# A change to a kernel

A Trainium2 kernel in raw Bass. Each change is traced through the code before it is run; then its result is given, and at the end why.

## The inputs

The reference program's inputs, by name, type and shape:

~~~text
x: float32 [12500, 64]
src: int32 [212500]
dst: int32 [212500]
edge_attr_64: float32 [212500, 64]
edge_weight: float32 [212500]
L0_gnn_Wf1: float32 [64, 64]
L0_gnn_bf1: float32 [64]
L0_gnn_Wf2: float32 [64, 64]
L0_gnn_bf2: float32 [64]
L0_gnn_Wl: float32 [64, 64]
L0_gnn_bl: float32 [64]
L0_gnn_gamma: float32 [64]
L0_gnn_beta: float32 [64]
L1_gnn_W1: float32 [64, 64]
L1_gnn_b1: float32 [64]
L1_gnn_W2: float32 [64, 64]
L1_gnn_b2: float32 [64]
~~~

## The kernel

This version passes the check below. Parts that the changes do not touch are left out, as marked.

~~~python
from contextlib import ExitStack
import concourse.bass as bass
from concourse import mybir
F32 = mybir.dt.float32
BF16 = mybir.dt.bfloat16
I32 = mybir.dt.int32
ALU = mybir.AluOpType
ACT = mybir.ActivationFunctionType
AX = mybir.AxisListType
P = 128
D = 64
T = 8
S = 4
TQ = 4
ROWS_Q = TQ * P
PARTS = 3
SHARE = 2
LOADS = 4
# ... lines 19 to 23 left out
RW = 3 * D + 4
RUN = 26
EXTRA = 30
LEVELS = 7
SW = 3 * D + 2
# ... lines 29 to 37 left out
def program(nc, n_nodes, n_edges, x, src, dst, dst_next, ew, rbf, w, out, wxh_rows, x1_rows, sorted_rows, q_block_row,
            seed_rows, rel_rows, region_rows, run_rows, key_rows, part_rows):
    NB, NBP, NG, NQ = sizes(n_nodes, n_edges)
# ... lines 41 to 50 left out
    with ctx:
# ... lines 52 to 85 left out
        HELD = 4 * TQ * D // 2
        buffers = max(S * T * (W + D) + S * T * D, (2 * LOADS + 2) * HELD + 2 * TQ * P + 8 * D)
# ... lines 88 to 90 left out
        def carve(layer, *shapes):
            at, found = 0, []
            for n, *dims in shapes:
                size = 1
                for d in dims:
                    size *= d
                names = "abc"[:len(dims)]
                for _ in range(n):
                    a = spaces[layer][:, at:at + size]
                    found.append(a.rearrange(f"p ({' '.join(names)}) -> p {' '.join(names)}",
                                             **dict(zip(names, dims))))
                    at += size
            assert at <= spaces[layer].shape[1]
            return found
        tmp_space = sb("tmp_space", [P, max(NBP * PARTS * D // 2, 4 * LOADS * TQ * W + 2 * LOADS * HELD)])
        tmp = tmp_space[:, 0:NBP * D].rearrange("p (b d) -> p b d", d=D)
        wxh = tmp_space[:, 0:NBP * PARTS * D // 2].bitcast(BF16).rearrange("p (b c d) -> p b c d", c=PARTS, d=D)
# ... lines 108 to 120 left out
        onehot_n = lambda u: onehot[u][:, :, :].rearrange("p t n -> p (t n)").rearrange("p (n t) -> p n t", t=T)
# ... lines 122 to 142 left out
        run = sb("run", [P, NB])
        base = sb("base", [P, NB])
# ... lines 145 to 154 left out
        f_s = sb("f_s", [P, T, D])
        iota_i = f_s.rearrange("p t d -> p (t d)")[:, 0:2 * P].bitcast(I32)
        rest = sb("rest", [P, T * D])
        q_rows = [tmp_space[:, u * 4 * TQ * W:(u + 1) * 4 * TQ * W].rearrange("p (q t w) -> p q t w", q=4, t=TQ)
# ... lines 159 to 174 left out
        sorted_i, local_i, near_i = (sb(f"{k}_i", [P, 1], I32) for k in ("sorted", "local", "near"))
# ... lines 176 to 179 left out
        FZ = (CAP - KEEP) // P * RW // 2
# ... lines 181 to 183 left out
        ps_t, ps_h, ps_f, ps_x = (a[:, k * T * D:(k + 1) * T * D] for a in (ps_th, ps_fx) for k in range(2))
        ps_rank = pb("ps_rank", [P, 512])
        ps_cnt = pb("ps_cnt", [P, 512])
        ps_agg = [pb(f"ps_agg{u}", [P, 512]) for u in range(2)]
        def count_of(i, j, back=0):
            return i * S + (S + 1 + j - back)
# ... lines 190 to 194 left out
            def step(ins):
                ins.then_inc(s, 1)
                n[0] += 1
                e.wait_ge(s, n[0])
# ... lines 199 to 208 left out
        def counting(layer, hi):
# ... lines 210 to 220 left out
            def vector(e):
# ... lines 222 to 228 left out
                with e.Fori(0, NG // (2 * HG)) as i:
                    for u in range(2):
                        e.wait_ge(c_mm[u], i + 1)
                        for n, of, to in ((NA, eighth, eighth_of), (8, place, place_of)):
                            tiles_ = of[:, bass.ds(i * (2 * HG * T) + u * HG * T, HG * T)]
                            last = e.tensor_tensor(
                                to[u][:, :, :, :],
                                tiles_.rearrange("p (g t) -> p g t", t=T).unsqueeze(2).broadcast_to([P, HG, n, T]),
                                iota[:, 0:n].unsqueeze(1).unsqueeze(3).broadcast_to([P, HG, n, T]), ALU.is_equal)
# ... lines 238 to 244 left out
                step(e.tensor_tensor(pair.rearrange("p (b t) -> p b t", t=T),
                                     ps_cnt[0:M, 0:8 * T].rearrange("p (b t) -> p b t", t=T),
# ... lines 247 to 249 left out
                step(e.tensor_tensor(spread.rearrange("p (a b) -> p a b", b=8),
                                     block_of.unsqueeze(2).broadcast_to([M, NA, 8]),
                                     at_block[:, None, :].broadcast_to([M, NA, 8]), ALU.mult))
                e.wait_ge(c_tot, 2)
                step(e.tensor_copy(cnt[0][:, :], ps_rank[:, 0:NB]))
# ... lines 255 to 267 left out
                step(e.tensor_tensor(
                    q_cmp[:, :, :], a[:, None, :].broadcast_to([P, QC, NB]),
                    q_num[:, :].unsqueeze(2).broadcast_to([P, QC, NB]), ALU.is_le))
                step(e.tensor_reduce(q_blk[:, :], q_cmp[:, :, :], AX.X, ALU.add))
                step(e.tensor_copy(q_blk_i[:, :], q_blk[:, :]))
                step(e.tensor_tensor(b[:, :], a[:, :], cnt[0][:, :], ALU.subtract))
                step(e.tensor_scalar(run[:, :], b[:, :], float(ROWS_Q), None, ALU.mult))
            n_spread = 6 + 4 + 5
            n_steps = n_spread + 6 + 2 * (NB - 1).bit_length() + 5
            def tensor(e):
                seed(e, *c_mm, n=1)
                counts = ps_cnt[0:NA * T, 0:8 * T]
# ... lines 280 to 290 left out
                e.matmul(ps_rank[:, 0:NBP], ones_f[0:NA * T, :], spread, start=True, stop=True).then_inc(c_tot, 1)
# ... lines 292 to 302 left out
        w_t, w_ev, w_f, w_b, w_add, w_hi, w_r1, w_mid, w_lo = (
            first(f"wxh_{k}") for k in ("t", "ev", "f", "b", "add", "hi", "r1", "mid", "lo"))
# ... lines 305 to 313 left out
        def set_up():
# ... lines 315 to 317 left out
            with nc.Block() as block:
                @block.gpsimd
                def _(e):
                    e.iota(iota_i, pattern=[[1, 2 * P]], base=0, channel_multiplier=0).then_inc(s_pool, 1)
                    e.iota(node_iota_i[:, :], pattern=[[P, 2]], base=0, channel_multiplier=1).then_inc(s_pool, 1)
                    e.iota(q_num_i[:, :], pattern=[[P, QC]], base=0, channel_multiplier=1).then_inc(s_pool, 1)
# ... lines 324 to 327 left out
                    for t in (ident, ident_b):
                        e.affine_select(out=t[:, :], in_=t[:, :], compare_op=ALU.not_equal, fill=1.0,
                                        base=0, pattern=[[-1, P]], channel_multiplier=1).then_inc(s_const, 1)
                    e.affine_select(out=shift[:, :], in_=shift[:, :], compare_op=ALU.not_equal, fill=1.0,
                                    base=EXTRA, pattern=[[-1, P]], channel_multiplier=1).then_inc(s_const, 1)
                    e.affine_select(out=tri[:, :], in_=ones[:, :], compare_op=ALU.is_gt, fill=0.0,
                                    base=0, pattern=[[1, P]], channel_multiplier=-1).then_inc(s_const, 1)
                    e.affine_select(out=before8[:, :, :], in_=before8[:, :, :], compare_op=ALU.is_gt, fill=0.0,
                                    base=0, pattern=[[1, T], [-1, T]], channel_multiplier=0).then_inc(s_const, 1)
# ... lines 337 to 340 left out
                def _(e):
# ... lines 342 to 348 left out
                    e.dma_start(region_rows[(NB - 1) * CAP:NB * CAP, :].rearrange("(p c k) w -> p c (k w)", p=P, k=FZ // (RW // 2)),
                                fill_zeros[:, None, :].broadcast_to([P, CAPT // (FZ // (RW // 2)), FZ])).then_inc(s_fill, 16)
# ... lines 351 to 358 left out
                def _(e):
                    for k, a in w.items():
                        e.dma_start(wts[k][:, :], a).then_inc(w_b, 16)
                    for c in range(NC):
                        e.wait_ge(r_t, c + 1)
                        e.copy(rel_t[:, c, :], ps_x[:, 0:P // 2].bitcast(BF16)).then_inc(r_ev, 1)
                    e.wait_ge(r_ev, NC)
                    e.dma_start(rel_rows.rearrange("(c t) p -> t c p", t=P), rel_t).then_inc(r_out, 16)
                    for g in range(GN):
                        e.wait_ge(w_t, g + 1)
                        e.wait_ge(w_f, g)
                        e.copy(in_t[:, :], ps_t[:, :]).then_inc(w_ev, 1)
                        for h in ((g - 1,) if g else ()) + ((g,) if g == GN - 1 else ()):
                            e.wait_ge(w_add, h + 1)
                            e.copy(wxh[:, h * T:(h + 1) * T, 0, :], wxh_f[:, h * T:(h + 1) * T, :]).then_inc(w_hi, 1)
                            e.wait_ge(w_r1, h + 1)
                            e.copy(wxh[:, h * T:(h + 1) * T, 1, :], f_s[:, :, :]).then_inc(w_mid, 1)
                    e.wait_ge(r_out, 16)
                @block.tensor
                def _(e):
# ... lines 379 to 392 left out
                    for c in range(NC):
                        e.wait_ge(r_ev, c)
                        e.transpose(ps_x[:, 0:P // 2].bitcast(BF16), rel[:, c * P:(c + 1) * P],
# ... lines 396 to 409 left out
                def _(e):
# ... lines 411 to 443 left out
                    step(e.tensor_tensor(spread, last, first, ALU.subtract))
# ... lines 445 to 452 left out
                    step(e.tensor_tensor(grouped(rel[:, 0:NT]), grouped(dst_f),
                                         first.unsqueeze(2).broadcast_to([P, NG, T]), ALU.subtract))
                    for g in range(GN):
# ... lines 456 to 461 left out
                        e.tensor_tensor(f_s[:, :, :], wxh_f[:, blocks, :], wxh[:, blocks, 0, :], ALU.subtract).then_inc(w_r1, 1)
                        e.wait_ge(w_mid, g + 1)
                        e.tensor_tensor(wxh[:, blocks, 2, :], f_s[:, :, :], wxh[:, blocks, 1, :],
                                        ALU.subtract).then_inc(w_lo, 1)
# ... lines 466 to 469 left out
                    step(e.tensor_copy(meta_f[:, :, 1], ew_s))
                    step(e.tensor_scalar(base_block[:, 0:NG], base_i[:, 0:NG], 7, None, ALU.logical_shift_right))
                    step(e.tensor_copy(spread, base_block[:, 0:NG]))
                    step(e.tensor_tensor(grouped(below), grouped(hi_d[:, :]),
                                         spread.unsqueeze(2).broadcast_to([P, NG, T]), ALU.subtract))
                    step(e.tensor_scalar(ind[:, :, 0], below, 0.5, None, ALU.is_lt))
                    step(e.tensor_scalar(ind[:, :, 1], below, 0.5, None, ALU.is_ge))
                    step(e.tensor_copy(block_iota[:, :, :], iota[:, 0:NB].unsqueeze(2).broadcast_to([P, NB, T])))
                    step(e.tensor_tensor(not_tri[:, :], ones[:, :], tri[:, :], ALU.subtract))
                    step(e.tensor_copy(iota_rep[:, :, :], iota[:, 1:P + 1].unsqueeze(2).broadcast_to([P, P, RUN])))
                    step(e.tensor_scalar(node_1, node_iota[:, 0:1], 1.0, None, ALU.add))
                    step(e.tensor_scalar(block_row, node_iota[:, 0:1], float(CAP), None, ALU.mult))
                    step(e.tensor_scalar(extra_row, node_iota[:, 0:1], float(EXTRA), float(RUN), ALU.is_lt, ALU.mult))
# ... lines 483 to 489 stand in the diff
            gate = only_if(flag_of(layer), False)
            with nc.Block() as block:
                @block.sync
                @gate
                def _(e):
                    for t, a in ((src_i, src), (dst_i, dst), (ew_s, ew)):
                        e.dma_start(t[:, :], a).then_inc(in_, 16)
                    e.wait_ge(in_, 48)
                    if layer:
                        e.dma_start(x1_rows.rearrange("(b p) d -> p b d", p=P), x1[:, 0:NB, :]).then_inc(x_, 16)
                        e.wait_ge(x_, 16)
                @block.vector
                @gate
# ... lines 503 to 513 left out
                def _(e):
                    if layer:
                        e.copy(agg[:, 0:NB, :], x1[:, 0:NB, :]).then_inc(u_, 1)
# ... lines 517 to 523 left out
        def messages(layer, hi, lo, idx, table):
            rows_, gathered_, rbf_ = (S, T, W), (S, T, D), (S, T * D)
            found = carve(layer, rows_, gathered_, rbf_)
            rows, gathered, rbf_s = found[0:S], found[S:2 * S], found[2 * S:3 * S]
# ... lines 528 to 530 left out
            gi, m, lo_w, oh, rk, bs, rn, ww, pr, pr2, c1, c2, c3, po, tr, ev, h1, si, f2, f1 = (
                shared_sem(f"m_{k}") for k in (
                    "gi", "m", "lo", "oh", "rk", "bs", "rn", "ww", "pr", "pr2", "c1", "c2", "c3", "po",
# ... lines 534 to 537 left out
            def sync(e):
                r = rbf.rearrange("(g p t) k -> g p (t k)", p=P, t=T)
                with e.Fori(0, passes) as i:
                    for j in range(S):
                        e.wait_ge(tr, count_of(i, j, S))
                        e.dma_start(rbf_s[j], r[bass.ds(i * S + j, 1), :, :].rearrange("g p n -> (g p) n")
                                    ).then_inc(ld[j], 16)
            def scalar(e):
                with e.Fori(0, passes) as i:
                    for j in range(S):
                        if layer == 0:
                            e.wait_ge(h1, count_of(i, j, 1))
                            e.wait_ge(tr, count_of(i, j))
                            e.copy(in_t[:, :], ps_t[:, :]).then_inc(ev, 1)
                        e.wait_ge(sc[j], i * (16 * T) + 16 * T)
                        e.copy(rows[j][:, :, D], lo[:, tiles(i, j)]).then_inc(lo_w, 1)
# ... lines 554 to 557 left out
                if layer == 0:
                    e.copy(agg[:, :, :], xs[:, :, :])
            def tensor(e):
                with e.Fori(0, passes) as i:
                    for j in range(S):
                        if layer == 0:
                            e.wait_ge(ld[j], i * 16 + 16)
                            e.wait_ge(ev, count_of(i, j, 1))
                            for t in range(T // 2):
                                last = e.transpose(ps_t[:, t * P:(t + 1) * P],
                                                   rbf_s[j][:, t * P:(t + 1) * P], ident[:, :])
# ... lines 569 to 571 left out
                        for t in range(T):
                            e.matmul(ps_rank[:, 0:NB], tri[:, :], onehot[j % 2][:, t, :],
                                     start=(t == 0), stop=(t == T - 1))
                        for t in range(T):
                            last = e.matmul(ps_cnt[:, 0:NB], ones[:, :], onehot[j % 2][:, t, :],
# ... lines 577 to 589 left out
            def vector(e):
                with e.Fori(0, passes) as i:
                    for j in range(S):
# ... lines 593 to 596 left out
                        e.wait_ge(ww, count_of(i, j, 2))
                        e.tensor_tensor(onehot[j % 2][:, :, :], hi[:, at].unsqueeze(2).broadcast_to([P, T, NB]),
                                        iota[:, None, 0:NB].broadcast_to([P, T, NB]), ALU.is_equal).then_inc(oh, 1)
                        e.wait_ge(c3, count_of(i, j, 1))
                        e.tensor_tensor(same[:, :, :], hi[:, at].unsqueeze(2).broadcast_to([P, T, T]),
                                        hi[:, at].unsqueeze(1).broadcast_to([P, T, T]), ALU.is_equal).then_inc(c1, 1)
# ... lines 603 to 607 left out
                        e.wait_ge(ww, count_of(i, j, 1))
                        e.wait_ge(rn, count_of(i, j, 1))
                        e.wait_ge(rk, count_of(i, j))
                        e.tensor_tensor(base[:, :], run[:, :], ps_rank[:, 0:NB], ALU.add).then_inc(bs, 1)
                        e.wait_ge(bs, count_of(i, j))
                        e.tensor_tensor(run[:, :], run[:, :], ps_cnt[:, 0:NB], ALU.add).then_inc(rn, 1)
                        e.wait_ge(pr, count_of(i, j, 1))
                        e.tensor_tensor(masked[:, :, :], onehot[j % 2][:, :, :],
                                        base[:, None, :].broadcast_to([P, T, NB]), ALU.mult).then_inc(ww, 1)
                        e.wait_ge(c3, count_of(i, j))
                        e.wait_ge(ww, count_of(i, j))
# ... lines 619 to 624 left out
                        if layer == 0:
                            e.wait_ge(m, count_of(i, j, 1))
                            e.wait_ge(f2, count_of(i, j))
                            e.tensor_tensor(f_s[:, :, :], ps_f[:, :].rearrange("p (t d) -> p t d", d=D),
# ... lines 629 to 632 left out
                        other = f_s[:, :, :] if layer == 0 else ew_s[:, at].unsqueeze(2).broadcast_to([P, T, D])
# ... lines 634 to 675 left out
            with nc.Block() as block:
                def part(seeds, body):
                    def run_(e):
                        seed(e, *seeds)
                        body(e)
                    return gate(run_)
                if layer == 0:
                    block.sync(part((), sync))
                block.scalar(part((ev, si, lo_w), scalar))
                block.tensor(part((rk, tr, h1, f2), tensor))
                block.vector(part((gi, oh, c1, c2, c3, bs, rn, ww, pr, pr2, po, f1, m), vector))
                block.gpsimd(part((), gpsimd))
        s_go = sem("s_go")
# ... lines 689 to 702 stand in the diff
            tr, ev, h1, si, f2, f1, xw, wi, oh, rk, c1, c2, c3, bs, ww, pr, pr2, po, m, hw, r1, mw, lw, me, ov, st, sd, ba = (
# ... lines 704 to 710 stand in the diff
            def after(body, i, j, by=1):
                body(i + (j + by) // S, (j + by) % S)
            with nc.Block() as block:
                @block.sync
                @cleared(1)
                @gate
                def _(e):
                    r = rbf.rearrange("(g p t) k -> g p (t k)", p=P, t=T)
                    q = rel_rows[0:NT, :].rearrange("(g t) p -> g (t p)", t=T)
                    with e.Fori(0, passes) as i:
                        for j in range(S):
                            e.wait_ge(tr, count_of(i, j, S))
                            e.dma_start(rbf_s[j], r[bass.ds(i * S + j, 1), :, :].rearrange("g p n -> (g p) n")
# ... lines 724 to 729 left out
                            e.dma_start(near[j], part_rows[bass.ds(first, P), :]).then_inc(nl[j], 16)
# ... lines 731 to 736 left out
                def _(e):
                    seed(e, ev, si, hw, mw, sd)
                    def which_side(i, j):
                        e.wait_ge(rk, count_of(i, j, 2))
                        e.copy(sides[j % 2], ind[:, tiles(i, j), :]).then_inc(sd, 1)
                    def inputs(i, j):
                        e.wait_ge(h1, count_of(i, j, 1))
                        e.wait_ge(tr, count_of(i, j))
                        e.copy(in_t[:, :], ps_t[:, :]).then_inc(ev, 1)
                    def hidden(i, j):
                        e.wait_ge(f2, count_of(i, j, 1))
                        e.wait_ge(h1, count_of(i, j))
                        e.activation(hid_t[:, :], ps_h[:, :], ACT.Silu, bias=wts["bf1"][:, 0:1]).then_inc(si, 1)
# ... lines 750 to 756 stand in the diff
                    def parts(i, j):
                        high_part(i, j)
                        middle_part(i, j)
                    for j in range(2):
                        which_side(0, j)
                        inputs(0, j)
                        hidden(0, j)
                    with e.Fori(0, passes - 1) as i:
                        for j in range(S):
                            parts(i, j)
                            after(which_side, i, j, 2)
                            after(inputs, i, j, 2)
                            after(hidden, i, j, 2)
# ... lines 770 to 775 left out
                @block.tensor
                @gate
                def _(e):
                    seed(e, rk, tr, h1, f2, xw)
                    e.matmul(ps_pairs[0:NB, 0:NBP], zeros[:, 0:NB], zeros[:, 0:NBP], start=True, stop=False).then_inc(f_zero, 1)
                    def inputs(i, j):
                        e.wait_ge(ld[j], i * 16 + 16)
                        e.wait_ge(ev, count_of(i, j, 1))
                        for t in range(T // 2):
                            last = e.transpose(ps_t[:, t * P:(t + 1) * P],
                                               rbf_s[j][:, t * P:(t + 1) * P], ident[:, :])
                        last.then_inc(tr, 1)
                    def hidden(i, j):
                        e.wait_ge(si, count_of(i, j, 1))
                        e.wait_ge(ev, count_of(i, j))
                        e.matmul(ps_h[:, :], wts["wf1"][:, :], in_t[:, :], start=True, stop=True).then_inc(h1, 1)
                    def blocks(i, j, b):
                        e.wait_ge(bs, count_of(i, j, 1))
                        for t in range(0, T, TQ):
                            e.matmul(counts, not_tri[:, :], onehot_n((j + 1) % 2)[:, :, t:t + TQ], start=(t == 0), stop=False)
                        e.wait_ge(oh, count_of(i, j))
                        for t in range(0, T, TQ):
                            e.matmul(counts, tri[:, :], onehot_n(j % 2)[:, :, t:t + TQ], start=False, stop=(t + TQ == T))
                        e.wait_ge(sd, count_of(i, j))
                        for t in range(T):
                            last = e.matmul(ps_pairs[0:NB, bass.ds(b, 2)], onehot_n(j % 2)[:, :, t], sides[j % 2][:, t, :],
                                            start=False, stop=False)
                        last.then_inc(rk, 1)
                    def nodes(i, j):
                        e.wait_ge(nl[j], i * 16 + 16)
                        e.wait_ge(m, count_of(i, j, 1))
                        e.wait_ge(wi, count_of(i, j))
                        for t in range(T):
                            for c in range(PARTS):
                                last = e.matmul(ps_x[:, t * D:(t + 1) * D], window_t[:, j % 2, t * P:(t + 1) * P],
                                                near[j][:, c * D:(c + 1) * D], start=(c == 0), stop=(c == PARTS - 1))
# ... lines 812 to 818 left out
                        last.then_inc(f2, 1)
                    def steady(i, j, ahead):
                        b = e.value_load(base_block[0:1, bass.ds(i * S + j, 1)], min_val=0, max_val=NB - 1)
                        blocks(i, j, b)
                        nodes(i, j)
                        if ahead:
                            after(inputs, i, j)
                        outputs(i, j)
                        if ahead:
                            after(hidden, i, j)
                    inputs(0, 0)
                    hidden(0, 0)
                    with e.Fori(0, passes - 1) as i:
                        for j in range(S):
                            steady(i, j, True)
                    for j in range(S):
                        steady(passes - 1, j, j + 1 < S)
                    e.wait_ge(bs, S * passes + S)
                    for t in range(0, T, TQ):
                        last = e.matmul(counts, not_tri[:, :], onehot_n((S - 1) % 2)[:, :, t:t + TQ],
                                        start=(t == 0), stop=(t + TQ == T))
                    last.then_inc(f_all, 1)
                    e.matmul(ps_pairs[0:NB, 0:NBP], zeros[:, 0:NB], zeros[:, 0:NBP], start=False, stop=True).then_inc(f_zero, 1)
                @block.vector
                @gate
                def _(e):
                    seed(e, oh, wi, c1, c2, c3, bs, ba, ww, pr, pr2, ov, st, po, f1, m, r1, lw, me)
                    def block_onehot(i, j):
                        e.wait_ge(rk, count_of(i, j, 1))
                        e.wait_ge(ww, count_of(i, j, 2))
                        e.tensor_tensor(onehot_n(j % 2), hi_s[:, tiles(i, j)].unsqueeze(1).broadcast_to([P, NB, T]),
                                        block_iota[:, :, :], ALU.is_equal).then_inc(oh, 1)
                    def node_window(i, j):
                        e.wait_ge(rl[j], i * 16 + 16)
# ... lines 853 to 855 left out
                    def earlier(i, j):
                        at = tiles(i, j)
                        e.wait_ge(c3, count_of(i, j, 1))
                        e.tensor_tensor(same[:, :, :], hi_s[:, at].unsqueeze(2).broadcast_to([P, T, T]),
                                        hi_s[:, at].unsqueeze(1).broadcast_to([P, T, T]), ALU.is_equal).then_inc(c1, 1)
                        e.wait_ge(sc[j], i * (16 * T) + 16 * T)
                        e.tensor_copy(rows_f[j][:, :, RW // 2 - 2:RW // 2], meta_f[:, at, :]).then_inc(me, 1)
                        e.wait_ge(c1, count_of(i, j))
                        e.tensor_tensor(same[:, :, :], same[:, :, :], before8[:, :, :], ALU.mult).then_inc(c2, 1)
                    def positions(i, j):
                        e.wait_ge(po, count_of(i, j, 1))
                        e.wait_ge(c2, count_of(i, j))
                        e.tensor_reduce(same8[:, :], same[:, :, :], AX.X, ALU.add).then_inc(c3, 1)
                        e.wait_ge(ww, count_of(i, j, 1))
                        e.wait_ge(rk, count_of(i, j))
                        e.wait_ge(ba, count_of(i, j, 1))
# ... lines 872 to 880 stand in the diff
                        e.tensor_reduce(rank8[:, :], masked_n.rearrange("p n t -> p t n"), AX.X, ALU.add).then_inc(pr, 1)
                        e.wait_ge(pr, count_of(i, j))
                        e.tensor_tensor(rank8[:, :], rank8[:, :], same8[:, :], ALU.add).then_inc(pr2, 1)
                        e.wait_ge(pr2, count_of(i, j))
                        e.tensor_scalar(over[:, :], rank8[:, :], CAP - 0.5, FAR, ALU.is_gt, ALU.mult).then_inc(ov, 1)
                        e.wait_ge(ov, count_of(i, j))
                        e.tensor_tensor(over[:, :], over[:, :], start_f[:, tiles(i, j)], ALU.add).then_inc(st, 1)
                        e.wait_ge(st, count_of(i, j))
                        e.tensor_tensor(pos[j][:, :], rank8[:, :], over[:, :], ALU.add).then_inc(po, 1)
                    def filters(i, j):
                        e.wait_ge(m, count_of(i, j, 1))
                        e.wait_ge(f2, count_of(i, j))
# ... lines 893 to 907 stand in the diff
                                        ALU.subtract).then_inc(lw, 1)
                    def steady(i, j):
                        products(i, j)
                        after(block_onehot, i, j)
                        after(node_window, i, j)
                        rest_part(i, j)
                        after(earlier, i, j)
# ... lines 915 to 920 stand in the diff
                    positions(0, 0)
                    filters(0, 0)
                    with e.Fori(0, passes - 1) as i:
                        for j in range(S):
                            steady(i, j)
                    for j in range(S - 1):
                        steady(passes - 1, j)
                    products(passes - 1, S - 1)
                    rest_part(passes - 1, S - 1)
                    low_part(passes - 1, S - 1)
# ... lines 931 to 937 stand in the diff
                    step(e.scalar_tensor_tensor(out=local_i[:, :], in0=low, scalar=float(KEEP) - 0.5, in1=flag_f,
                                                op0=ALU.is_gt, op1=ALU.mult))
                @block.gpsimd
                @gate
                def _(e):
                    for j in range(S):
                        e.dma_start(seed_rows[j:j + 1, :], zeros[0:1, 0:16]).then_inc(sc[j], 16 * T)
                    for j in range(S):
                        e.wait_ge(sc[j], 16 * T)
                    last_row = e.alloc_register("last_row")
                    e.reg_mov(last_row, NB * CAP - 1)
                    def scatter(i, j):
                        e.wait_ge(lw, count_of(i, j))
# ... lines 951 to 970 left out
        x1_parts = tmp_space[:, 0:NB * PARTS * D // 2].bitcast(BF16).rearrange("p (b c d) -> p b c d", c=PARTS, d=D)
        by_part = lambda ps: ps[:, 0:PARTS * D].rearrange("p (c d) -> p d c", c=PARTS)
        def region_sums():
            own = stage_sems(1)
            R = 4
            ring_f = [tmp_space[:, u * (CAPT * RW // 2):(u + 1) * (CAPT * RW // 2)] for u in range(R)]
            ring_b = [a.bitcast(BF16).rearrange("p (t w) -> p t w", w=RW) for a in ring_f]
            ring_t = [a.rearrange("p (t w) -> p t w", w=RW // 2) for a in ring_f]
# ... lines 979 to 990 left out
            ps_sum = [ps_t, ps_h, ps_f, ps_x]
            ps_table = ps_agg[1]
            ld = [own(f"b_ld{u}") for u in range(R)]
            kc, kd, oh, mm, red, ad, d_, tab, tot = (
                own(f"b_{k}") for k in ("kc", "kd", "oh", "mm", "red", "ad", "d", "tab", "tot"))
# ... lines 996 to 999 left out
            with nc.Block() as block:
# ... lines 1001 to 1012 left out
                def _(e):
                    for b in range(NB):
                        to = slice(b * CAPT, (b + 1) * CAPT)
                        e.wait_ge(ld[b % R], 16 * (b // R + 1))
                        e.copy(keys[:, :, to], ring_b[b % R][:, :, 3 * D:3 * D + 2].rearrange("p t k -> p k t")).then_inc(kc, 1)
                        e.copy(ew_k[:, to], ring_t[b % R][:, :, RW // 2 - 1]).then_inc(kd, 1)
                @block.tensor
                @gate
                def _(e):
                    for b in range(NB):
                        if b == STARTS - 2:
                            e.wait_ge(d_, n_counts)
                            e.matmul(ps_rank[0:NB, 0:NB], tri[0:NB, 0:NB], extras_b, start=True, stop=True)
                            e.matmul(ps_cnt[:, 0:NB], ones[0:NB, :], extras_b, start=True, stop=True).then_inc(tot, 1)
# ... lines 1027 to 1037 left out
                        for t in range(CAPT):
                            last = e.matmul(ps_sum[b % R][:, 0:PARTS * D], places[b % 2][:, :, t],
                                            ring_b[b % R][:, t, 0:PARTS * D], start=(t == 0), stop=(t == CAPT - 1))
# ... lines 1041 to 1043 left out
                def _(e):
                    step = stepper(e, d_)
                    e.memset(keys[:, :, NB * CAPT:KW], 0.0)
                    def counts():
# ... lines 1048 to 1055 left out
                        step(e.tensor_tensor(starts, a, pairs, ALU.subtract))
# ... lines 1057 to 1062 left out
                    def places_of_extras():
                        e.wait_ge(tot, 1)
                        step(e.tensor_copy(ranks, ps_rank[0:NB, 0:NB]))
                        step(e.tensor_reduce(high, ps_cnt[:, 0:NB], AX.X, ALU.max))
# ... lines 1067 to 1069 left out
                        step(e.tensor_tensor(chosen, places_, ranks.unsqueeze(2).broadcast_to([NB, NB, EXTRA]), ALU.is_ge))
                        step(e.tensor_tensor(not_past, places_, ends_.unsqueeze(2).broadcast_to([NB, NB, EXTRA]), ALU.is_lt))
# ... lines 1072 to 1075 left out
                        step(e.tensor_tensor(firsts[:, :, 0], starts, ranks, ALU.subtract))
                        step(e.tensor_tensor(firsts[:, :, 1], pairs, ranks, ALU.add))
                    def lists():
# ... lines 1079 to 1081 left out
                        step(e.tensor_scalar(base[:, :], listed[:, :, 1], extra_row, None, ALU.subtract))
                        step(e.tensor_tensor(valid, iota[:, None, 0:RUN].broadcast_to([P, NB, RUN]),
                                             base[:, :].unsqueeze(2).broadcast_to([P, NB, RUN]), ALU.is_lt))
# ... lines 1085 to 1109 left out
        def split_x1():
            own = stage_sems(1)
            size = -(-NB // 7)
            chunks = [slice(b, min(b + size, NB)) for b in range(0, NB, size)]
            h_, r_, m_, l_, kt, ke, kw = (own(f"p_{k}") for k in ("h", "r", "m", "l", "kt", "ke", "kw"))
# ... lines 1115 to 1118 left out
            with nc.Block() as block:
# ... lines 1120 to 1129 left out
                def _(e):
                    for k, (ps, a, b) in enumerate(halves):
                        e.wait_ge(kt, k + 1)
                        e.copy(across[:, a:b, :], ps[:, 0:(b - a) * (P // 2)].bitcast(BF16).rearrange("p (c q) -> p c q", q=P)
                               ).then_inc(ke, 1)
                    for c, at in enumerate(chunks):
                        e.copy(x1_parts[:, at, 0, :], x1[:, at, :]).then_inc(h_, 1)
                        if c:
                            e.wait_ge(r_, c)
                            e.copy(x1_parts[:, chunks[c - 1], 1, :], agg[:, chunks[c - 1], :]).then_inc(m_, 1)
                    e.wait_ge(r_, len(chunks))
                    e.copy(x1_parts[:, chunks[-1], 1, :], agg[:, chunks[-1], :]).then_inc(m_, 1)
                @block.gpsimd
                @gate
                def _(e):
                    for c, at in enumerate(chunks):
                        e.wait_ge(h_, c + 1)
                        e.tensor_tensor(agg[:, at, :], x1[:, at, :], x1_parts[:, at, 0, :], ALU.subtract).then_inc(r_, 1)
                @block.vector
                @gate
                def _(e):
                    for c, at in enumerate(chunks):
                        e.wait_ge(m_, c + 1)
                        e.tensor_tensor(x1_parts[:, at, 2, :], agg[:, at, :], x1_parts[:, at, 1, :], ALU.subtract).then_inc(l_, 1)
# ... lines 1154 to 1160 left out
        def source_rows():
            own = stage_sems(0)
            KB, OB = 3, 3
            U = CAPT // 2
# ... lines 1165 to 1168 left out
            msg = [spaces[1][:, at + u * U * D:at + (u + 1) * U * D].rearrange("p (t d) -> p t d", d=D) for u in range(2)]
# ... lines 1170 to 1172 left out
            rows_b = [a.rearrange("p (t w) -> p t w", w=SW) for a in rows_d]
            at = OB * CAPT * SW // 2
            left = [flat[:, at:at + U * D], flat[:, at + U * D:at + 2 * U * D], spaces[1][:, free:free + U * D]]
            left = [a.rearrange("p (t d) -> p t d", d=D) for a in left]
            ps_rows = [a[:, 0:U * D].rearrange("p (t d) -> p t d", d=D) for a in (ps_th, ps_fx)]
            ld, st = [own(f"g_ld{u}") for u in range(KB)], [own(f"g_st{u}") for u in range(OB)]
            oh, mm, m, hw, r1, mw, lw, dw, z_ = (own(f"g_{k}") for k in ("oh", "mm", "m", "hw", "r1", "mw", "lw", "dw", "z"))
# ... lines 1180 to 1182 left out
            with nc.Block() as block:
# ... lines 1184 to 1205 left out
                def _(e):
# ... lines 1207 to 1213 left out
                    def multiply(n):
                        e.wait_ge(mm, n + 1)
                        if n >= 2:
                            e.wait_ge(hw, n - 1)
                            e.wait_ge(r1, n - 1)
                        e.tensor_tensor(msg[n % 2], ps_rows[n % 2],
                                        ew_k[:, n * U:(n + 1) * U].unsqueeze(2).broadcast_to([P, U, D]),
                                        ALU.mult).then_inc(m, 1)
                    def low_part(n):
                        e.wait_ge(mw, n + 1)
                        to = rows_b[n // 2 % OB][:, half(n), :]
                        e.tensor_tensor(to[:, :, 2 * D:3 * D], left[n % 3], to[:, :, D:2 * D], ALU.subtract).then_inc(lw, 1)
# ... lines 1226 to 1236 left out
                def _(e):
                    for n in range(NU):
# ... lines 1239 to 1241 left out
                        for t in range(U):
                            for c in range(PARTS):
                                last = e.matmul(ps_rows[n % 2][:, t, :], which[n % 2][:, t * P:(t + 1) * P],
                                                x1_parts[:, n // 2, c, :], start=(c == 0), stop=(c == PARTS - 1))
# ... lines 1246 to 1248 left out
                def _(e):
                    def high_part(n):
                        b = n // 2
                        if n % 2 == 0:
# ... lines 1253 to 1256 left out
                            e.copy(rows_b[b % OB][:, :, 3 * D], keys[:, 1, b * CAPT:(b + 1) * CAPT]).then_inc(dw, 1)
                        e.wait_ge(m, n + 1)
                        e.copy(rows_b[b % OB][:, half(n), 0:D], msg[n % 2]).then_inc(hw, 1)
                    def middle_part(n):
                        e.wait_ge(r1, n + 1)
                        e.copy(rows_b[n // 2 % OB][:, half(n), D:2 * D], left[n % 3]).then_inc(mw, 1)
# ... lines 1263 to 1269 left out
                def _(e):
                    e.memset(flat[:, 0:OB * CAPT * SW // 2], 0.0).then_inc(z_, 1)
                    for n in range(NU):
                        e.wait_ge(hw, n + 1)
                        if n >= 3:
                            e.wait_ge(lw, n - 2)
                        e.tensor_tensor(left[n % 3], msg[n % 2], rows_b[n // 2 % OB][:, half(n), 0:D],
                                        ALU.subtract).then_inc(r1, 1)
        def run_sums():
            own = stage_sems(1)
# ... lines 1280 to 1289 left out
            ps_sum = [ps_t, ps_h, ps_f, ps_x]
            xg = [sem(f"t_xg{u}") for u in range(R)]
            pl, oh, mm, red, ad = (own(f"t_{k}") for k in ("pl", "oh", "mm", "red", "ad"))
            gate = only_if(near_i, True)
            with nc.Block() as block:
# ... lines 1295 to 1315 left out
                def _(e):
# ... lines 1317 to 1320 left out
                    for c in range(NB):
# ... lines 1322 to 1328 left out
                        e.tensor_tensor(places[c % 2], place[c % 2].unsqueeze(1).broadcast_to([P, P, RUN]),
# ... lines 1330 to 1335 left out
                def _(e):
                    for c in range(NB):
# ... lines 1338 to 1340 left out
                        for t in range(RUN):
                            last = e.matmul(ps_sum[c % 4][:, 0:PARTS * D], places[c % 2][:, :, t],
                                            ring_b[c % R][:, t, 0:PARTS * D], start=(t == 0), stop=(t == RUN - 1))
                        last.then_inc(mm, 1)
        def reduce_rows(layer):
            found = carve(layer, (2, HELD), (LOADS, 2 * HELD), (2, TQ * P), (2, 4, D))
            rows_of = lambda a: a.rearrange("p (n d) -> p n d", d=D)
            at = 4 * LOADS * TQ * W
            early = [tmp_space[:, at + n * HELD:at + (n + 1) * HELD] for n in range(2 * LOADS)]
            parts = [[rows_of(a.bitcast(BF16)) for a in (early[u], early[LOADS + u], found[u % 2])]
                     for u in range(LOADS)]
            left = [rows_of(a) for a in found[2:2 + LOADS]]
            q_onehot = [a.bitcast(BF16).rearrange("p (t n) -> p t n", t=2 * TQ) for a in found[2 + LOADS:4 + LOADS]]
            sums = found[4 + LOADS:]
            slot_sums = lambda u: ps_agg[u % 2][:, 0:4 * D].rearrange("p (q d) -> p q d", d=D)
            data = [a.rearrange("p q t w -> p (q t) w")[:, :, 0:D] for a in q_rows]
            ld = [shared_sem(f"r_ld{u}") for u in range(LOADS)]
            oh, mm, ev, ac, p1, p2, p3, r1, r1_v = (
                shared_sem(f"r_{k}") for k in ("oh", "mm", "ev", "ac", "p1", "p2", "p3", "r1", "r1_v"))
            pool_tiles, vector_tiles = slice(0, 4 * TQ - SHARE), slice(4 * TQ - SHARE, 4 * TQ)
# ... lines 1361 to 1370 left out
            with nc.Block() as block:
                @block.sync
                @only
                def _(e):
                    r = sorted_rows.rearrange("(c q p t) w -> c p q (t w)", q=4, p=P, t=TQ)
# ... lines 1376 to 1385 left out
                def _(e):
                    seed(e, p1, p2, ev, n=LOADS)
                    def first_part(i, u):
                        e.wait_ge(ld[u], i * 16 + 16)
                        e.wait_ge(mm, pair(i, 2 * u + 1, 2 * LOADS))
                        e.copy(parts[u][0], data[u]).then_inc(p1, 1)
                    def second_part(i, u):
                        e.wait_ge(r1, slot(i, u))
                        e.wait_ge(r1_v, slot(i, u))
                        e.copy(parts[u][1], left[u]).then_inc(p2, 1)
                    def take_sums(i, u):
                        e.wait_ge(ac, group(i, 4 * u + 3, 8))
                        e.wait_ge(mm, pair(i, 2 * u + 1))
                        e.copy(sums[u % 2], slot_sums(u)).then_inc(ev, 1)
# ... lines 1400 to 1415 left out
                def _(e):
                    seed(e, r1, n=LOADS)
                    seed(e, ac, n=4 * LOADS)
                    def first_part(i, u):
                        e.wait_ge(p3, slot(i, u, LOADS))
                        e.wait_ge(p1, slot(i, u))
                        e.tensor_tensor(left[u][:, pool_tiles, :], data[u][:, pool_tiles, :],
                                        parts[u][0][:, pool_tiles, :], ALU.subtract).then_inc(r1, 1)
# ... lines 1424 to 1444 left out
                def _(e):
                    seed(e, mm, n=2 * LOADS)
                    with e.Fori(0, passes) as i:
                        for u in range(LOADS):
                            e.wait_ge(p3, slot(i, u))
                            e.wait_ge(ev, slot(i, u, 2))
                            for k in range(2):
                                e.wait_ge(oh, pair(i, 2 * u + k))
                                for n in range(2 * TQ):
                                    q, t = 2 * k + n // TQ, n % TQ
                                    for c in range(PARTS):
                                        last = e.matmul(slot_sums(u)[:, q, :], q_onehot[k][:, n, :],
                                                        parts[u][c][:, q * TQ + t, :],
                                                        start=(t == 0 and c == 0), stop=(t == TQ - 1 and c == PARTS - 1))
# ... lines 1459 to 1461 left out
                def _(e):
                    seed(e, oh, n=2 * LOADS)
                    seed(e, p3, r1_v, n=LOADS)
                    def first_part(i, u):
                        e.wait_ge(p3, slot(i, u, LOADS))
                        e.wait_ge(p1, slot(i, u))
                        e.tensor_tensor(left[u][:, vector_tiles, :], data[u][:, vector_tiles, :],
                                        parts[u][0][:, vector_tiles, :], ALU.subtract).then_inc(r1_v, 1)
                    def rows_onehot(i, u, k):
                        e.wait_ge(mm, pair(i, 2 * u + k, 2))
                        place = q_rows[u][:, 2 * k:2 * k + 2, :, D:D + 1]
                        e.tensor_tensor(q_onehot[k],
                                        place.rearrange("p q t w -> p (q t) w").broadcast_to([P, 2 * TQ, P]),
                                        iota[:, None, 0:P].broadcast_to([P, 2 * TQ, P]), ALU.is_equal).then_inc(oh, 1)
                    def sums_of(i, u, ahead):
# ... lines 1477 to 1479 left out
                        e.tensor_tensor(parts[u][2], left[u], parts[u][1], ALU.subtract).then_inc(p3, 1)
# ... lines 1481 to 1489 left out
        def center(e, step, at):
# ... lines 1491 to 1494 left out
            return e.tensor_tensor(a, a, mean.unsqueeze(2).broadcast_to([P, n, D]), ALU.subtract)
# ... lines 1496 to 1499 left out
        def scale(e, step, to, at):
            step(e.reciprocal(stat[0][:, at], stat[1][:, at]))
            by = stat[0][:, at].unsqueeze(2).broadcast_to([P, at.stop - at.start, D])
# ... lines 1503 to 1510 left out
        def node_update():
            own = stage_sems(0)
            d_, g_, cen, sq, var, rt, nrm, gam, cen2, sq2, var2, rt2, nrm2 = (own(f"n0_{k}") for k in (
# ... lines 1514 to 1591 left out
        def node_mlp():
            own = stage_sems(0)
            d_, t_, ev, h1, re, f2, f1, b_, cen, sq, var, rt, nrm, o_ = (own(f"n1_{k}") for k in (
# ... lines 1595 to 1685 left out
def kernel(x, src, dst, edge_attr_64, edge_weight, L0_gnn_Wf1, L0_gnn_bf1, L0_gnn_Wf2, L0_gnn_bf2, L0_gnn_Wl,
# ... lines 1687 to 1692 left out
    NB, NBP, NG, NQ = sizes(n_nodes, n_edges)
# ... lines 1694 to 1722 left out
    part_rows = nc.dram_tensor("part_rows", (NBP * P, PARTS * D), BF16).ap()
# ... lines 1724 to 1728 left out
    region_rows = nc.dram_tensor("region_rows", (NB * CAP, RW // 2), F32).ap()
# ... lines 1730 to 1736 left out
~~~

## The check

Each version is built for the chip and then run in the instruction-level simulator with its race detector on. The run must end, and the outputs must be finite and agree with the reference within bounds. A version can fail by a data race, a semaphore race, a deadlock, NaN or inf, wrong values, a read of memory that it has not written, or a refusal by the build. The simulator fills memory that was never written with NaN and refuses most reads of bytes that still belong to an earlier tile.

## Change 1, to the kernel above

~~~diff
--- before.py
+++ after.py
@@ -483,7 +483,6 @@
                     step(e.tensor_tensor(extra_row, extra_row, node_iota[:, 0:1], ALU.mult))
                     step(e.scalar_tensor_tensor(out=start_f, in0=hi_s, scalar=float(CAP), in1=far, op0=ALU.mult, op1=ALU.add))
                     step(e.memset(onehot[1][:, :, :], 0.0))
-                    step(e.memset(base[:, :], 0.0))
         def reload(layer):
             in_, d_, x_, u_ = (shared_sem(f"reload_{k}") for k in ("in", "d", "x", "u"))
             word = tmp_space[:, 0:NT].bitcast(I32)
@@ -689,14 +688,15 @@
         ps_pairs = ps_agg[0]
         def sorted_messages():
             own = stage_sems(0)
-            found = carve(0, (S, T * RW // 2), (S, T * D), (2, T, D), (S, PARTS * D // 2), (2, T))
+            found = carve(0, (S, T * RW // 2), (S, T * D), (S, PARTS * D // 2), (2, T))
             rows_f = [a.rearrange("p (t w) -> p t w", t=T) for a in found[0:S]]
             rows_b = [a.bitcast(BF16).rearrange("p (t w) -> p t w", t=T) for a in found[0:S]]
-            rbf_s, msg = found[S:2 * S], found[2 * S:2 * S + 2]
-            near = [a.bitcast(BF16) for a in found[2 * S + 2:3 * S + 2]]
-            sides = [a.bitcast(BF16).rearrange("p (t k) -> p t k", k=2) for a in found[3 * S + 2:3 * S + 4]]
+            rbf_s = found[S:2 * S]
+            near = [a.bitcast(BF16) for a in found[2 * S:3 * S]]
+            sides = [a.bitcast(BF16).rearrange("p (t k) -> p t k", k=2) for a in found[3 * S:3 * S + 2]]
             counts = ps_rank[:, 0:NB * TQ]
-            left = rest[:, :].rearrange("p (t d) -> p t d", d=D)
+            base_ps = ps_rank[:, NB * TQ:NB * (TQ + 1)]
+            msg, left = (a[:, 0:T * D].rearrange("p (t d) -> p t d", d=D) for a in (ps_cnt, ps_agg[1]))
             masked_n = masked[:, :, :].rearrange("p t n -> p (t n)").rearrange("p (n t) -> p n t", t=T)
             ld, rl, nl = ([own(f"f_{k}_{j}") for j in range(S)] for k in ("ld", "rl", "nl"))
             sc = [sem(f"f_sc_{j}") for j in range(S)]
@@ -704,7 +704,7 @@
                 own(f"f_{k}") for k in (
                     "tr", "ev", "h1", "si", "f2", "f1", "xw", "wi", "oh", "rk", "c1", "c2", "c3", "bs", "ww",
                     "pr", "pr2", "po", "m", "hw", "r1", "mw", "lw", "me", "ov", "st", "sd", "ba"))
-            f_end, f_zero, f_all = own("f_end"), own("f_zero"), own("f_all")
+            f_end, f_zero, f_all, f_base = own("f_end"), own("f_zero"), own("f_all"), own("f_base")
             passes = NG // S
             tiles = lambda i, j: bass.ds(i * (S * T) + j * T, T)
             gate = only_if(sorted_i, True)
@@ -750,7 +750,7 @@
                     def high_part(i, j):
                         e.wait_ge(sc[j], i * (16 * T) + 16 * T)
                         e.wait_ge(m, count_of(i, j))
-                        e.copy(rows_b[j][:, :, 0:D], msg[j % 2]).then_inc(hw, 1)
+                        e.copy(rows_b[j][:, :, 0:D], msg).then_inc(hw, 1)
                     def middle_part(i, j):
                         e.wait_ge(r1, count_of(i, j))
                         e.copy(rows_b[j][:, :, D:2 * D], left).then_inc(mw, 1)
@@ -872,9 +872,9 @@
                         e.tensor_reduce(run[:, :], counts.rearrange("p (n t) -> p n t", t=TQ), AX.X, ALU.add).then_inc(bs, 1)
                         e.wait_ge(pr, count_of(i, j, 1))
                         e.wait_ge(bs, count_of(i, j))
-                        e.tensor_tensor(base[:, :], base[:, :], run[:, :], ALU.add).then_inc(ba, 1)
+                        e.tensor_tensor(base_ps, base_ps, run[:, :], ALU.add).then_inc(ba, 1)
                         e.wait_ge(ba, count_of(i, j))
-                        e.tensor_tensor(masked_n, onehot_n(j % 2), base[:, :].unsqueeze(2).broadcast_to([P, NB, T]),
+                        e.tensor_tensor(masked_n, onehot_n(j % 2), base_ps.unsqueeze(2).broadcast_to([P, NB, T]),
                                         ALU.mult).then_inc(ww, 1)
                         e.wait_ge(c3, count_of(i, j))
                         e.wait_ge(ww, count_of(i, j))
@@ -893,15 +893,16 @@
                         e.tensor_tensor(f_s[:, :, :], ps_f[:, :].rearrange("p (t d) -> p t d", d=D),
                                         wts["bf2"][:, None, :].broadcast_to([P, T, D]), ALU.add).then_inc(f1, 1)
                     def products(i, j):
-                        e.wait_ge(hw, count_of(i, j, 2))
+                        e.wait_ge(hw, count_of(i, j, 1))
+                        e.wait_ge(r1, count_of(i, j, 1))
                         e.wait_ge(f1, count_of(i, j))
                         e.wait_ge(xw, count_of(i, j))
-                        e.tensor_tensor(msg[j % 2], ps_x[:, :].rearrange("p (t d) -> p t d", d=D), f_s[:, :, :],
+                        e.tensor_tensor(msg, ps_x[:, :].rearrange("p (t d) -> p t d", d=D), f_s[:, :, :],
                                         ALU.mult).then_inc(m, 1)
                     def rest_part(i, j):
                         e.wait_ge(lw, count_of(i, j, 1))
                         e.wait_ge(hw, count_of(i, j))
-                        e.tensor_tensor(left, msg[j % 2], rows_b[j][:, :, 0:D], ALU.subtract).then_inc(r1, 1)
+                        e.tensor_tensor(left, msg, rows_b[j][:, :, 0:D], ALU.subtract).then_inc(r1, 1)
                     def low_part(i, j):
                         e.wait_ge(mw, count_of(i, j))
                         e.tensor_tensor(rows_b[j][:, :, 2 * D:3 * D], left, rows_b[j][:, :, D:2 * D],
@@ -915,6 +916,8 @@
                         low_part(i, j)
                         after(positions, i, j)
                         after(filters, i, j)
+                    e.memset(base_ps, 0.0).then_inc(f_base, 1)
+                    e.wait_ge(f_base, 1)
                     block_onehot(0, 0)
                     node_window(0, 0)
                     earlier(0, 0)
@@ -931,7 +934,7 @@
                     step = stepper(e, f_end)
                     e.wait_ge(f_all, 1)
                     step(e.tensor_reduce(run[:, :], counts.rearrange("p (n t) -> p n t", t=TQ), AX.X, ALU.add))
-                    step(e.tensor_tensor(run[:, :], run[:, :], base[:, :], ALU.add))
+                    step(e.tensor_tensor(run[:, :], run[:, :], base_ps, ALU.add))
                     step(e.tensor_reduce(high, run[:, :], AX.X, ALU.max))
                     step(e.tensor_reduce(low, run[:, 0:NB - 1], AX.X, ALU.min))
                     step(e.tensor_scalar(flag_f, high, float(CAP) + 0.5, None, ALU.is_lt))
~~~

### Trace

1. Hunks in order.
 - Set-up drops `step(e.memset(base[:, :], 0.0))`; SBUF `base`.
 - `carve(0, ...)` loses `(2, T, D)`; `near` and `sides` indices shift down by two.
 - New views: `base_ps = ps_rank[:, NB * TQ:NB * (TQ + 1)]`, beside `counts = ps_rank[:, 0:NB * TQ]`; `msg` on `ps_cnt`, `left` on `ps_agg[1]`.
 - New semaphore `f_base`.
 - `high_part` reads the single `msg`.
 - `positions` accumulates into and reads `base_ps`.
 - `products` waits `hw` one back and `r1` one back; `rest_part` reads `msg` from PSUM.
 - The vector body gains a memset of `base_ps` with `f_base`.
 - The closing sum reads `base_ps`.

2. Does dropping the set-up memset leave a stale read of SBUF `base`? In `messages`, `e.tensor_tensor(base[:, :], run[:, :], ps_rank[:, 0:NB], ALU.add)` writes before `masked` reads. `lists` writes `base[:, :]` from `listed` before `valid` reads it. In the sorted stage every printed use is now `base_ps`. `step` waits on its own count, so one step fewer moves no constant inside the stepper; whether an outside wait counts set-up steps is in lines left out. This closes on the printed writers.

3. Carve indices: `found[0:4]` rows, `[4:8]` rbf_s, `[8:12]` near, `[12:14]` sides. With S = 4 the slices are `found[S:2*S]`, `found[2*S:3*S]`, `found[3*S:3*S+2]`. All agree, and the space shrinks.

4. Operand legality. `products` reads `ps_x` (PSUM) and `f_s` (SBUF), writes `msg` as 8 × 64 = 512 fp32, one bank. `rest_part` reads `msg` (PSUM) and `rows_b` (SBUF). `low_part` reads `left` (PSUM) and `rows_b` (SBUF). The base add reads `base_ps` and `run`; the mask reads `onehot` and `base_ps`; the last sum reads `run` and `base_ps`. Each has one PSUM tensor input, the limit that the Trainium skill's PSUM page sets for VectorE. The PSUM writes are fp32 if `pb` gives fp32, as the 512-wide shape suggests. ScalarE may read PSUM. `base_ps` needs 5·NB ≤ 512, so NB ≤ 102; NB's value is not printed. GpSimd's printed sorted code touches neither `msg` nor `left`.

5. Single `msg`, hand run. `seed` gives S early counts, so `count_of(0,0,1)` = 4 is met by seeds. products(0,0): `hw` 4, `r1` 4, passes; it raises `m` to 5. high_part(0,0) waits `m` 5, reads `ps_cnt`, raises `hw` to 5. rest_part(0,0) waits `hw` 5, reads `msg`, raises `r1` to 5. products(0,1) waits `hw` 5 and `r1` 5 before overwriting. Middle trip i=1, j=2: `count_of(1,2,1)` = 4+5+2-1 = 10, the count after slot (1,1). The last trip, `products(passes - 1, S - 1)`, follows rest_part of S-2 the same way. No overwrite precedes a read.

6. `ps_cnt` across engines: ScalarE reads after `m`; VectorE's next access waits `hw`. No printed sorted matmul writes `ps_cnt` (812 to 818 are left out). `left` in `ps_agg[1]`: rest_part writes, ScalarE reads after `r1`, low_part reads after `mw`, the next rest_part waits `lw` one back. `ps_pairs` is `ps_agg[0]`, a different bank. These two moves are ordered.

7. Deadlock from the tighter waits? products(i,j+1) needs `hw` and `r1` of slot j. rest_part(i,j) already waited that `hw` and issued that `r1` earlier in steady(i,j). ScalarE's high_part needs only `sc` and `m`. No cycle arises.

8. Now `base_ps`. Data: does a `start=True` matmul on `counts` wipe it? The PSUM page says `first_mm` clears bits over the whole 2 KiB bank, not data, and VectorE writes ignore the bits. So the accumulated base survives as data.

9. Does anything keep TensorE out of the bank while VectorE uses `base_ps`? The `ps_rank` shape `[P, 512]` makes `counts` and `base_ps` one bank, on the same partitions. VectorE in positions(i,j): the reduce of `counts` does `.then_inc(bs, 1)`; next `e.tensor_tensor(base_ps, base_ps, run[:, :], ALU.add).then_inc(ba, 1)`; next the mask reads `base_ps` and increments `ww`. TensorE in blocks(i,j+1) does `e.wait_ge(bs, count_of(i, j, 1))`, which for slot j+1 is the `bs` of slot j, then issues `e.matmul(counts, not_tri[:, :], onehot_n((j + 1) % 2)..., start=(t == 0), stop=False)`. That `bs` fires before the base add and before the mask. The old `base` lived in SBUF, so `bs` alone was the right release; now it releases the bank two accesses early.

10. Does another wait on TensorE's path cover it? Take slot 1: positions(0,1) on VectorE, blocks(0,2) on TensorE. Between blocks(0,1) and blocks(0,2) TensorE runs nodes(0,1): `m` of slot 0, raised in products(0,0) before positions(0,1); `wi` of slot 1, raised in node_window(0,1), also earlier. inputs(0,2) waits `ld` and `ev`; hidden(0,2) waits `si` and `ev`, ScalarE counts fed by TensorE's `tr` and `h1`. outputs(0,1)'s waits are partly in lines 812 to 818; a wait there on slot 1's `f1` would order it, but filters(0,1) raises `f1` only after `e.wait_ge(f2, count_of(i, j))`, and `f2` of that slot comes from outputs(0,1) itself, so such a wait would be a cycle. A wait on slot 1's `ww` or `ba` is not printed. The later `oh` wait in blocks(0,2) does order the `tri` matmuls: VectorE issues block_onehot(0,2) in steady(0,1), after positions(0,1). It stands after the `not_tri` matmuls, which therefore stay free.

11. So the `not_tri` writes of blocks(0,2) may run with the base add and the mask read of slot 1. The same holds at each slot to the last, where `e.wait_ge(bs, S * passes + S)` precedes the closing `counts` matmuls while VectorE may still be in the last mask.

12. The start: the new `e.memset(base_ps, 0.0)` follows `seed(e, ..., bs, ...)`. TensorE's blocks(0,0) waits `bs` at `count_of(0,0,1)` = 4, satisfied by that seed. `f_base` is waited only by VectorE. TensorE's first `not_tri` matmul is thus unordered with the memset too. inputs(0,0) on `ld` usually delays TensorE, but that is timing, not an order.

13. Bytes differ: `counts` ends at column 4·NB, `base_ps` starts there. The PSUM page states that a TensorE write and a VectorE read or write in one bank and quadrant collide even at disjoint columns, raising `PSUM_COLLISION`, with colliding reads wrong and writes mostly dropped. Disjoint bytes give no cover.

14. Weighing: the single-buffered `msg` and the PSUM `left` are well ordered. The fault is `base_ps` in the bank that TensorE re-enters on `bs` alone, together with the memset outside any TensorE wait. No dependency separates these on any schedule, though actual overlap depends on timing, since nodes and outputs stand between blocks calls. The forecast is a PSUM bank conflict found by the race detector; a pass remains possible if only coincident or overlapping-byte accesses are flagged.

Verdict before the run: it fails with a data race (chance of passing: 25 in 100).

### Result

The version failed with a data race.

~~~text
PsumBankConflict: PSUM bank conflict (core 0): PE WRITE(ps_rank) and the earlier DVE WRITE(ps_rank) both use PSUM bank 4, partitions 0-31, and nothing orders them: the earlier instruction is DVE instruction #98 and engine PE is only synchronized with DVE instructions through #97.
Prior Instruction I-1751 : DVE Memset out=[dt.float32@ps_rank_set+392:[[512, 128], [1, 98]]] mode=Const constant=0  update:S[stage0_43]++1
Current Instruction I-1130 :  PE Matmult wait:S[stage0_25]>=R[PE_tmp_1127] out=[dt.float32@ps_rank_set:[[512, 128], [1, 392]]] in=[dt.bfloat16@onehot1_set:[[784, 128], [8, 98], [1, 4]], dt.bfloat16@not_tri_set:[[128, 128], [1, 128]]] start_tensor_calc=True stop_tensor_calc=False tile_size=(128, 128) tile_position=(0, 0) 
~~~

## Trying a fix

Steps 9, 11 and 12 found it. The message shows step 12's pair: DVE Memset #98 at `ps_rank_set+392` (4 * NB, NB = 98) and the `not_tri` Matmult, PE synchronized only through #97. The repair gives PE `f_base` for the memset, and `ww` instead of `bs` before each re-entry, the closing one included.

~~~diff
--- before.py
+++ after.py
@@ -778,4 +778,5 @@
                 def _(e):
                     seed(e, rk, tr, h1, f2, xw)
+                    e.wait_ge(f_base, 1)
                     e.matmul(ps_pairs[0:NB, 0:NBP], zeros[:, 0:NB], zeros[:, 0:NBP], start=True, stop=False).then_inc(f_zero, 1)
                     def inputs(i, j):
@@ -791,5 +792,5 @@
                         e.matmul(ps_h[:, :], wts["wf1"][:, :], in_t[:, :], start=True, stop=True).then_inc(h1, 1)
                     def blocks(i, j, b):
-                        e.wait_ge(bs, count_of(i, j, 1))
+                        e.wait_ge(ww, count_of(i, j, 1))
                         for t in range(0, T, TQ):
                             e.matmul(counts, not_tri[:, :], onehot_n((j + 1) % 2)[:, :, t:t + TQ], start=(t == 0), stop=False)
@@ -834,5 +835,5 @@
                     for j in range(S):
                         steady(passes - 1, j, j + 1 < S)
-                    e.wait_ge(bs, S * passes + S)
+                    e.wait_ge(ww, S * passes + S)
                     for t in range(0, T, TQ):
                         last = e.matmul(counts, not_tri[:, :], onehot_n((S - 1) % 2)[:, :, t:t + TQ],
~~~

`ww` of a slot follows its reduce, base add and mask on VectorE, so all three bank accesses precede the next `not_tri` matmul; `f_base` covers the memset. The seeds and one increment per slot give `ww` the same counts as `bs`. No cycle arises: the mask needs only `rk` of its own slot. The space is unchanged, 490 columns of 512. The remaining risk is a second fault in left-out lines or in how the zeroed base survives `start=True`. Chance of passing: 83 in 100.

The patched version passed the check.

The run passed, so the named pair is now ordered. The patched version was not run on a chip. The patch cures the fault: `f_base` covers the memset, `ww` the base add and mask. It gives up the overlap of those two with the next `not_tri` matmuls. No run tested a hunk alone. In the forecast, "the mask needs only `rk` of its own slot" is false: `e.wait_ge(ba, count_of(i, j))` also precedes it.

## Why change 1 failed

The deciding rule is from the Trainium skill's PSUM page: two engines that access one bank and quadrant at the same time collide even at disjoint columns. Before the change `base` lay in SBUF, so `bs`, raised by the last VectorE read of `counts`, released the bank rightly, and the memset of `base` did not touch it. A run on a chip can be harmed when the accesses overlap, by `PSUM_COLLISION`, wrong VectorE reads and mostly dropped VectorE writes; no chip run of this kernel is shown.

The trace in hindsight. The trace reached the reported cause. Steps 12 and 13 decide the case and hold: the seed lets the first matmul pass the memset, and disjoint columns give no cover.

The recount holds: `count_of(0,0,1)` is 4, `count_of(1,2,1)` is 10, and 5·NB ≤ 512 gives NB ≤ 102 (NB is 98).

The result settles step 4's open NB and the fp32 of `ps_rank`, and the doubt in step 14 about disjoint bytes: they are flagged. Steps 9 to 11 describe a second fault, `bs` releasing the bank before the add and mask. The simulator stopped at the memset, so no run showed that fault by itself; the patched version lacks it through `ww`. Its pass also agrees with step 8, that the base survives `start=True`.

Step 10 rests partly on the left-out `outputs` lines, and step 12's remark that `ld` usually delays TensorE is a guess.

To carry over. When a VectorE accumulator moves from SBUF into spare columns of a PSUM bank that matmuls rewrite, recheck every TensorE wait on that bank against the accumulator's last access, and against its first clear where a seed meets the first wait.
